# A change to a kernel

A Trainium2 kernel in Tile for eight cores. Each change is traced through the code before it is run; then its result is given, and at the end why.

## The inputs

From the reference program:

~~~python
kernel_name = 'mk_prb_d1_jaxref_r8_3d8673'
~~~

The reference program's inputs, by name, type and shape, before any split over the cores:

~~~text
L0_attn_x: bfloat16 [2, 1024, 256]
L0_attn_qkv_w: bfloat16 [16, 48]
L0_attn_conv_w0: bfloat16 [8, 1, 3, 3]
L0_attn_conv_b0: bfloat16 [8]
L0_attn_conv_w1: bfloat16 [8, 1, 3, 3]
L0_attn_conv_b1: bfloat16 [8]
L0_attn_proj_w: bfloat16 [16, 16]
L0_attn_proj_b: bfloat16 [16]
L0_attn_ln_w: bfloat16 [16]
L0_attn_ln_b: bfloat16 [16]
L0_ffn_gate_weight: bfloat16 [16, 256]
L0_ffn_e_score_correction_bias: bfloat16 [16]
L0_ffn_gate_proj: bfloat16 [16, 176, 256]
L0_ffn_up_proj: bfloat16 [16, 176, 256]
L0_ffn_down_proj: bfloat16 [16, 256, 176]
L0_ffn_shared_gate_w: bfloat16 [352, 256]
L0_ffn_shared_up_w: bfloat16 [352, 256]
L0_ffn_shared_down_w: bfloat16 [256, 352]
~~~

## The kernel

This version passes the check below. Lines that stand in the diff are not repeated here, as marked.

~~~python
# ... lines 1 to 3 stand in the diff
A = mybir.AluOpType
F = mybir.ActivationFunctionType
X = mybir.AxisListType.X
BF = mybir.dt.bfloat16
F32 = mybir.dt.float32
I32 = mybir.dt.int32
ALL = ("core_a", "core_b", "hbm")
def input_shard_spec():
    return {
        "L0_ffn_gate_proj": (ALL, None, None),
# ... lines 14 to 19 stand in the diff
    c["ident"] = np.eye(128)
    c["m8"] = (p[:, None] // 16 == np.arange(8)[None]).astype(float)
    c["mi"] = ((p[:, None] // 8) % 8 == np.arange(8)[None]).astype(float)
    c["ones"] = (p[:, None] // 8 == np.arange(16)[None]).astype(float)
    sh = np.zeros((128, 3, 8))
    for d in range(3):
# ... lines 26 to 55 stand in the diff
    def nosync(later, first):
        tc.add_manual_dep(
            later.ins,
            first.ins.name,
# ... lines 60 to 66 stand in the diff
            return pp.tile(list(shape), dt, name=name, tag="mm", bufs=5)
# ... lines 68 to 74 stand in the diff
        for k in gsrc:
# ... lines 76 to 86 stand in the diff
            SY.dma_start(
                out=dn[:, hh, 0:352].rearrange("p (e i) -> p e i", e=2),
                in_=ins["L0_ffn_down_proj"][:, hh * 128 : hh * 128 + 128, :].rearrange("e h i -> h e i"),
            )
        SY.dma_start(out=xf_[:], in_=xfv[pid // 4, pid % 4])
        for k, (e, s) in gsrc.items():
            SY.dma_start(out=wn[k][0:96, 2, :], in_=ef[k][256:352, :])
            SY.dma_start(out=wn[k][96:128, 2, :], in_=ins[s][bass.ds(pid * 32, 32), :])
        sd = ins["L0_ffn_shared_down_w"].rearrange("(hh p) i -> p hh i", p=128)
        SY.dma_start(out=dn[:, :, 352:384], in_=sd[:, :, bass.ds(pid * 32, 32)])
        for k, (e, s) in gsrc.items():
            SY.dma_start(out=wn[k][0:96, 3, :], in_=ins[s][256:352, :])
        SY.dma_start(out=dn[:, :, 384:480], in_=sd[:, :, 256:352])
# ... lines 100 to 105 stand in the diff
        for i in range(2):
            G.dma_start(
                out=s17[8 * i : 8 * i + 8, 16:25],
                in_=ins[f"L0_attn_conv_w{i}"].rearrange("c o a b -> c (o a b)"),
            )
            G.dma_start(out=s17[8 * i : 8 * i + 8, 25:26], in_=ins[f"L0_attn_conv_b{i}"][:][:, None])
        gw = sb.tile([16, 256], BF, name="gw")
        G.dma_start(out=gw[:], in_=ins["L0_ffn_gate_weight"][:, :])
        rbias = sb.tile([128, 16], BF, name="rbias")
        G.dma_start(out=rbias[:], in_=ins["L0_ffn_e_score_correction_bias"][:][None, :].broadcast_to([128, 16]))
        tiny = C["tiny"].rearrange("p (a e) -> p a e", a=2)
        lnw = sb.tile([128, 16], BF, name="lnw")
# ... lines 118 to 233 stand in the diff
            for i, w in enumerate("gu"):
                for hh in range(2):
                    o = i * 256 + hh * 128
                    T.transpose(pk[:, o : o + 128], wn[w][:, k, hh * 128 : hh * 128 + 128], C["ident"])
# ... lines 238 to 277 stand in the diff
                    for j2 in range(2):
                        jp = jh * 2 + j2
                        T.matmul(
                            p1[:, j2, :],
                            kr[:, n, 2 * jp : 2 * jp + 2].rearrange("p a b c -> p (a b c)"),
                            xt[:, hh, :],
                            start=True,
# ... lines 285 to 333 stand in the diff
        G.tensor_copy(idf[:], C["ident"])
        pxf = psum("pxf", (128, 2, 256))
        for f in range(2):
            for hh in range(2):
                T.transpose(pxf[:, hh, f * 128 : f * 128 + 128], xnf[:, f, hh * 128 : hh * 128 + 128], idf[:])
        xtb = sb.tile([128, 2, 256], BF, name="xtb")
        xtf = sb.tile([128, 2, 256], F32, name="xtf")
        S.copy(xtb[:], pxf[:])
        V.tensor_copy(xtf[:], pxf[:])
        pgw = psum("pgw", (128, 2, 16), BF)
        for hh in range(2):
            T.transpose(pgw[:, hh, :], gw[:, hh * 128 : hh * 128 + 128], C["ident"][0:16, 0:16])
        gwt = sb.tile([128, 2, 16], F32, name="gwt")
        V.tensor_copy(gwt[:], pgw[:])
# ... lines 348 to 356 stand in the diff
        S.activation(sg[:], plg[:], F.Exp, scale=-1.0)
        V.tensor_scalar(sg[:], sg[:], 1.0, None, A.add)
        V.reciprocal(sg[:], sg[:])
        sc = small("scb")
        V.tensor_tensor(sc[:], sg[:], rbias[:, None, :].broadcast_to([128, 2, 16]), A.add)
        s4 = sc[:].rearrange("p f (g e) -> p (f g) e", e=4)
        m2 = small("m2", (128, 8, 2))
        a2 = small("a2", (128, 8, 2))
        V.tensor_tensor(m2[:], s4[:, :, 0:2], s4[:, :, 2:4], A.max)
        V.tensor_tensor(a2[:], s4[:, :, 0:2], s4[:, :, 2:4], A.add)
        gs = small("gs", (128, 8))
        g2 = small("g2", (128, 8))
        V.tensor_tensor(gs[:], m2[:, :, 0], m2[:, :, 1], A.add)
        V.tensor_tensor(g2[:], a2[:, :, 0], a2[:, :, 1], A.max)
        V.tensor_tensor(gs[:], gs[:], g2[:], A.max)
        gv = gs[:].rearrange("p (f g) -> p f g", f=2)
        h1 = small("h1", (128, 2, 2))
        h2 = small("h2", (128, 2, 2))
        V.tensor_tensor(h1[:], gv[:, :, 0:2], gv[:, :, 2:4], A.max)
        V.tensor_tensor(h2[:], gv[:, :, 0:2], gv[:, :, 2:4], A.min)
        t2 = small("t2", (128, 2))
        V.tensor_tensor(t2[:], h1[:, :, 0], h1[:, :, 1], A.min)
        t3 = small("t3", (128, 2))
        V.tensor_tensor(t3[:], h2[:, :, 0], h2[:, :, 1], A.max)
        V.tensor_tensor(t2[:], t2[:], t3[:], A.max)
        gm = small("gm", (128, 2, 4))
        V.tensor_tensor(gm[:], gv, t2[:, :, None].broadcast_to([128, 2, 4]), A.is_ge)
        gme = gm[:].rearrange("p f g -> p (f g)")[:, :, None].broadcast_to([128, 8, 4])
# ... lines 385 to 392 stand in the diff
        top = small("top", (128, 2, 8))
        for f in range(2):
            V.max(top[:, f, :], tmp[:, f, :])
        sel = small("sel")
        V.tensor_tensor(sel[:], tmp[:], top[:, :, 5:6].broadcast_to([128, 2, 16]), A.is_ge)
        V.tensor_tensor(sel[:], sel[:], sg[:], A.mult)
        den = small("den", (128, 2))
        V.tensor_reduce(den[:], sel[:], X, A.add)
        V.tensor_scalar(den[:], den[:], 1e-20, None, A.add)
        V.reciprocal(den[:], den[:])
        comb = small("comb")
        V.scalar_tensor_tensor(comb[:], sel[:], 2.5, den[:, :, None].broadcast_to([128, 2, 16]), A.mult, A.mult)
        pct = psum("pct", (16, 256))
# ... lines 406 to 412 stand in the diff
        cbe = cbdram[0:16, :].rearrange("(r e) t -> e r t", e=2)
        for k, parts in enumerate([[(0, 128, 0)], [(0, 48, 0), (48, 128, 1)], [(0, 96, 1), (96, 128, 2)]]):
# ... lines 415 to 431 stand in the diff
            else:
                nosync(m, first)
# ... lines 434 to 477 stand in the diff
        sq = sb.tile([128, 32, 16], F32, name="sq")
        S.activation(sq[:], attv, F.Square)
# ... lines 480 to 495 stand in the diff
            A.add,
        )
        SY.dma_start(out=zdram[:, :].rearrange("(a p) f -> p a f", p=128), in_=z[:].rearrange("p a c t -> p a (c t)"))
        gz = sb.tile([128, 2, 256], BF, name="gz")
        SY.dma_start(
            out=gz[:].rearrange("p s (v t) -> p (s v) t", v=16),
            in_=zdram[:, :].rearrange("(k sv) (c t) -> c k sv t", k=8, c=16),
        )
        hres = sb.tile([128, 2, 256], F32, name="hres")
        G.tensor_tensor(hres[:], gz[:], xf_[:], A.add)
        pl = psum("pl", (128, 640), BF)
        for i, w in enumerate("gu"):
            for hh in range(2):
                T.transpose(
                    pl[:, i * 192 + hh * 96 : i * 192 + hh * 96 + 96],
                    wn[w][0:96, 3, hh * 128 : hh * 128 + 128],
                    C["ident"][0:96, 0:96],
                )
        for hh in range(2):
            T.transpose(pl[0:96, 384 + hh * 128 : 512 + hh * 128], dn[:, hh, 384:480], C["ident"])
# ... lines 516 to 528 stand in the diff
                    for hh in range(2):
                        if k == "l":
# ... lines 531 to 564 stand in the diff
~~~

## The check

Each version is built for the chip and then run in the instruction-level simulator with its race detector on. The run must end, and the outputs must be finite and agree with the reference within bounds. A version can fail by a data race, a semaphore race, a deadlock, NaN or inf, wrong values, a read of memory that it has not written, or a refusal by the build. The simulator fills memory that was never written with NaN and refuses most reads of bytes that still belong to an earlier tile. Tile gives a tile its slot at its first write; tiles of one tag take their slots in the order in which the code first writes them, while other ready work may be reordered; a deadlock over slots is found when the kernel is built.

## Change 1, to the kernel above

~~~diff
--- before.py
+++ after.py
@@ -1,3 +1,4 @@
+import ml_dtypes
 import numpy as np
 import concourse.bass as bass
 from concourse import mybir
@@ -14,6 +15,12 @@
         "L0_ffn_up_proj": (ALL, None, None),
         "L0_ffn_down_proj": (ALL, None, None),
     }
+def _pack(c):
+    off, o = {}, 0
+    for k, v in c.items():
+        off[k] = (o, v.shape[1])
+        o += v.shape[1]
+    return np.concatenate(list(c.values()), 1).astype(ml_dtypes.bfloat16), off
 def _consts():
     p = np.arange(128)
     c = {}
@@ -26,30 +33,20 @@
         sh[:64, d, :] = (p[:64, None] // 8) == (np.arange(8)[None] + d - 1)
     c["sh"] = sh.reshape(128, 24)
     c["tiny"] = np.tile((np.arange(16) + 1.0) * 1e-30, (128, 2))
-    r16 = np.zeros((128, 128))
-    r16[:16] = p[None, :] % 16 == np.arange(16)[:, None]
-    c["r16"] = r16
-    r8a = np.zeros((128, 128))
-    r8a[:8] = p[None, :] % 8 == np.arange(8)[:, None]
-    r8b = np.zeros((128, 128))
-    r8b[8:16] = p[None, :] % 8 == np.arange(8)[:, None]
-    c["r8a"] = r8a
-    c["r8b"] = r8b
-    off, o = {}, 0
-    for k, v in c.items():
-        off[k] = (o, v.shape[1])
-        o += v.shape[1]
-    return np.concatenate(list(c.values()), 1).astype(np.float32), off
+    d = {}
+    d["r16"] = (p[None, :] % 16 == np.arange(16)[:, None]).astype(float)
+    d["r8a"] = (p[None, :] % 8 == np.arange(16)[:, None]).astype(float)
+    d["r8b"] = (p[None, :] % 8 + 8 == np.arange(16)[:, None]).astype(float)
+    return _pack(c), _pack(d)
 def kernel(tc, ins, outs):
     nc = tc.nc
     V, S, G, T, SY = nc.vector, nc.scalar, nc.gpsimd, nc.tensor, nc.sync
     x = ins["L0_attn_x"]
     out = outs[0]
     GROUPS = [list(range(8))]
-    cnp, coff = _consts()
-    NC_ = cnp.shape[1]
-    import ml_dtypes
-    cdram = nc.inline_tensor(cnp.astype(ml_dtypes.bfloat16), name="kconsts")
+    (cnp, coff), (dnp, doff) = _consts()
+    cdram = nc.inline_tensor(cnp, name="kconsts")
+    ddram = nc.inline_tensor(dnp, name="kselect")
     zdram = nc.dram_tensor("zperm", [256, 256], BF)
     cbdram = nc.dram_tensor("combt", [17, 256], BF)
     pid = nc.partition_id()
@@ -60,7 +57,7 @@
             mybir.DependencyInfo(mybir.DependencyClass.NoSync, mybir.DependencyReason.DATA),
             reason="bank opens first",
         )
-    with tc.sbuf_pool(name="sb", bufs=1) as sb, tc.sbuf_pool(name="wk", bufs=3) as wk, tc.psum_pool(
+    with tc.sbuf_pool(name="sb", bufs=1) as sb, tc.sbuf_pool(name="wk", bufs=4) as wk, tc.psum_pool(
         name="ps", bufs=1
     ) as pp:
         def psum(name, shape=(128, 512), dt=F32):
@@ -68,7 +65,7 @@
         xa = sb.tile([128, 2, 256], BF, name="xa")
         xf_ = sb.tile([128, 2, 256], BF, name="xf")
         xrows = x.rearrange("b h w -> (b h) w")
-        cst = sb.tile([128, NC_], BF, name="cst")
+        cst = sb.tile([128, cnp.shape[1]], BF, name="cst")
         C = {k: cst[:, o : o + n] for k, (o, n) in coff.items()}
         wn = {}
         gsrc = {"g": ("L0_ffn_gate_proj", "L0_ffn_shared_gate_w"), "u": ("L0_ffn_up_proj", "L0_ffn_shared_up_w")}
@@ -76,11 +73,11 @@
             wn[k] = sb.tile([128, 4, 256], BF, name=f"wn{k}")
         dn = sb.tile([128, 2, 480], BF, name="dn")
         ef = {k: ins[e].rearrange("e i h -> (e i) h") for k, (e, s) in gsrc.items()}
-        SY.dma_start(out=cst[:], in_=cdram[:, :])
         xav = xrows.rearrange("(b a k q r) w -> b q a k r w", b=2, a=2, k=4, q=4, r=32)
         xfv = xrows.rearrange("(b p q s) w -> b q p s w", b=2, p=128, q=4, s=2)
         for a in range(2):
-            SY.dma_start(out=xa[:, a, :], in_=xav[pid // 4, pid % 4, a])
+            S.dma_start(out=xa[:, a, :], in_=xav[pid // 4, pid % 4, a])
+        SY.dma_start(out=cst[:], in_=cdram[:, :])
         for k in gsrc:
             SY.dma_start(out=wn[k][:, 0:2, :], in_=ef[k][0:256, :].rearrange("(k p) h -> p k h", p=128))
         for hh in range(2):
@@ -100,6 +97,9 @@
         s17 = sb.tile([17, 26], BF, name="s17")
         V.memset(s17[:], 1.0)
         wq = sb.tile([16, 48], BF, name="wq")
+        sel_ = sb.tile([16, dnp.shape[1]], BF, name="sel_")
+        D = {k: sel_[:, o : o + n] for k, (o, n) in doff.items()}
+        G.dma_start(out=sel_[:], in_=ddram[:, :])
         G.dma_start(out=wq[:], in_=ins["L0_attn_qkv_w"][:, :])
         G.dma_start(out=s17[0:16, 0:16], in_=ins["L0_attn_proj_w"][:, :])
         G.dma_start(out=s17[16:17, 0:16], in_=ins["L0_attn_proj_b"][:][None, :])
@@ -118,116 +118,9 @@
         G.dma_start(out=lnw[:], in_=ins["L0_attn_ln_w"][:][None, :].broadcast_to([128, 16]))
         lnb = sb.tile([128, 16], BF, name="lnb")
         G.dma_start(out=lnb[:], in_=ins["L0_attn_ln_b"][:][None, :].broadcast_to([128, 16]))
-        def rsqrt(v, shape, iters=3):
-            n = "rs%d" % nc_count()
-            yi = sb.tile(shape, I32, name=n + "i")
-            V.tensor_scalar(yi[:], v.bitcast(I32), 1, None, A.logical_shift_right)
-            V.tensor_scalar(yi[:], yi[:], -1.0, float(0x5F3759DF), A.mult, A.add)
-            y = yi[:].bitcast(F32)
-            t = sb.tile(shape, F32, name=n + "t")
-            yo = sb.tile(shape, F32, name=n + "y")
-            for i in range(iters):
-                V.tensor_tensor(t[:], y, y, A.mult)
-                V.scalar_tensor_tensor(t[:], t[:], -0.5, v, A.mult, A.mult)
-                V.scalar_tensor_tensor(yo[:], t[:], 1.5, y, A.add, A.mult)
-                y = yo[:]
-            return y
-        cnt = [0]
-        def nc_count():
-            cnt[0] += 1
-            return cnt[0]
-        def layernorm(src, dst, name):
-            st = sb.tile([128, 2, 6], F32, name=name + "st")
-            mv = sb.tile([128, 2, 2], F32, name=name + "mv")
-            for a in range(2):
-                V.bn_stats(st[:, a, :], src[:, a, :])
-            for a in range(2):
-                V.bn_aggr(mv[:, a, :], st[:, a, :])
-            ve = sb.tile([128, 2], F32, name=name + "ve")
-            V.tensor_scalar(ve[:], mv[:, :, 1], 1e-5, None, A.add)
-            r = rsqrt(ve[:], [128, 2])
-            for a in range(2):
-                V.tensor_scalar(dst[:, a, :], src[:, a, :], mv[:, a, 0:1], r[:, a : a + 1], A.subtract, A.mult)
-        xna = sb.tile([128, 2, 256], BF, name="xna")
-        layernorm(xa, xna, "la")
-        pt = psum("xtp", (128, 2, 256), BF)
-        for a in range(2):
-            for hh in range(2):
-                T.transpose(pt[:, hh, a * 128 : a * 128 + 128], xna[:, a, hh * 128 : hh * 128 + 128], C["ident"])
-        xt = sb.tile([128, 2, 256], BF, name="xt")
-        V.tensor_copy(xt[:], pt[:])
-        pw = psum("pw", (128, 48))
-        T.matmul(pw[:], C["r16"][0:16, :], wq[:], start=True, stop=True)
-        bd = sb.tile([128, 6, 8, 8], BF, name="bd")
-        m8 = C["m8"]
-        wrep = sb.tile([128, 48], BF, name="wrep")
-        S.copy(wrep[:], pw[:])
-        for gi in range(6):
-            V.tensor_tensor(
-                bd[:, gi, :, :],
-                m8[:, :, None].broadcast_to([128, 8, 8]),
-                wrep[:, gi * 8 : gi * 8 + 8][:, None, :].broadcast_to([128, 8, 8]),
-                A.mult,
-            )
-        dup = sb.tile([128, 2, 2, 64], BF, name="dup")
-        for br in range(2):
-            for jj in range(2):
-                G.tensor_copy(dup[:, br, jj, :], bd[:, br].rearrange("p t c -> p (t c)"))
-        kr = sb.tile([128, 2, 8, 8, 8], BF, name="kr")
-        for n, gi in ((0, 2), (1, 4)):
-            V.tensor_copy(kr[:, n], bd[:, gi][:, :, None, :].broadcast_to([128, 8, 8, 8]))
-        msum = sb.tile([17, 1], F32, name="msum")
-        V.tensor_reduce(msum[:], s17[:, 0:16], X, A.add)
-        V.tensor_scalar(msum[:], msum[:], 1.0 / 16, None, A.mult)
-        c17 = sb.tile([17, 25], BF, name="c17")
-        V.tensor_scalar(c17[:, 0:16], s17[:, 0:16], msum[:], None, A.subtract)
-        V.tensor_copy(c17[:, 16:25], s17[:, 16:25])
-        pj = psum("pj", (128, 2, 25))
-        T.matmul(pj[:, 0, :], C["r8a"][0:16, :], c17[0:16, :], start=True, stop=True)
-        T.matmul(pj[:, 1, :], C["r8b"][0:16, :], c17[0:16, :], start=True, stop=True)
-        pjs = sb.tile([128, 2, 25], F32, name="pjs")
-        S.copy(pjs[:], pj[:])
-        pb = sb.tile([128, 2, 8, 16], BF, name="pb")
-        for br in range(2):
-            V.tensor_tensor(
-                pb[:, br],
-                C["mi"][:, :, None].broadcast_to([128, 8, 16]),
-                pjs[:, br, 0:16][:, None, :].broadcast_to([128, 8, 16]),
-                A.mult,
-            )
-        tsh = sb.tile([64, 8], F32, name="tsh")
-        sh = C["sh"].rearrange("p (d i) -> p d i", d=3)
-        V.tensor_scalar(tsh[:], sh[0:64, 0, :], pjs[0:64, 0, 19:20], None, A.mult)
-        for d in (1, 2):
-            V.scalar_tensor_tensor(tsh[:], sh[0:64, d, :], pjs[0:64, 0, 19 + d : 20 + d], tsh[:], A.mult, A.add)
-        cr = sb.tile([64, 4, 128], BF, name="cr")
-        V.tensor_tensor(
-            cr[:, 3, :].rearrange("p (i c) -> p i c", i=8),
-            tsh[:, :, None].broadcast_to([64, 8, 16]),
-            pjs[0:64, 0, 0:16][:, None, :].broadcast_to([64, 8, 16]),
-            A.mult,
-        )
-        for d in range(3):
-            V.tensor_scalar(
-                cr[:, d, :], pb[0:64, 1].rearrange("p i c -> p (i c)"), pjs[0:64, 1, 17 + 3 * d : 18 + 3 * d], None, A.mult
-            )
-        pvt = psum("pvt", (64, 2, 128), BF)
-        for br in range(2):
-            T.transpose(pvt[:, br, :], bd[:, 4 + br].rearrange("p t c -> p (t c)"), C["ident"])
-        vt = sb.tile([64, 2, 128], BF, name="vt")
-        S.copy(vt[:], pvt[:])
-        pwc = psum("pwc", (128, 3, 128))
-        T.matmul(pwc[:, 0, :], vt[:, 1, :], cr[:, 0, :], start=True, stop=True)
-        T.matmul(pwc[:, 1, :], vt[:, 1, :], cr[:, 1, :], start=True, stop=False)
-        T.matmul(pwc[:, 1, :], vt[:, 0, :], cr[:, 3, :], start=False, stop=True)
-        T.matmul(pwc[:, 2, :], vt[:, 1, :], cr[:, 2, :], start=True, stop=True)
-        wc = sb.tile([128, 3, 128], BF, name="wc")
-        S.copy(wc[:], pwc[:])
-        cb = sb.tile([17, 128], BF, name="cb")
-        V.tensor_copy(cb[:], s17[:, 25:26].broadcast_to([17, 128]))
-        pbias = sb.tile([17, 16, 16], BF, name="pbias")
-        V.tensor_copy(pbias[:], c17[:, 0:16][:, None, :].broadcast_to([17, 16, 16]))
-        mine = sb.tile([128, 3, 768], BF, name="mine")
+        eps = sb.tile([128, 1], F32, name="eps")
+        V.memset(eps[:], 1e-5)
+        mine = [sb.tile([128, 768], BF, name=f"mine{k}") for k in range(3)]
         every = [sb.tile([128, 8, 768], BF, name=f"every{k}") for k in range(3)]
         for k in range(3):
             pk = psum(f"wt{k}", (128, 768), BF)
@@ -238,40 +131,87 @@
             for hh in range(2):
                 o = 512 + hh * 128
                 T.transpose(pk[:, o : o + 128], dn[:, hh, k * 128 : k * 128 + 128], C["ident"])
-            if k % 2:
-                V.tensor_copy(mine[:, k, :], pk[:])
-            else:
-                S.copy(mine[:, k, :], pk[:])
+            S.copy(mine[k][:], pk[:])
         with tc.collective(replica_groups=GROUPS, shared_outs=[e[:] for e in every], sems=3) as cc:
             for k in range(3):
                 inc = cc.remote_dma_broadcast_einops(
-                    every[k][:], mine[:, k, :], remote_sem=cc.sems[k], repeat="R p f -> S p R f"
+                    every[k][:], mine[k][:], remote_sem=cc.sems[k], repeat="R p f -> S p R f"
                 )
                 cc.wait_inc(cc.sems[k], inc, acquire=[every[k][:]])
+        def rsqrt(v, shape, name):
+            yi = sb.tile(shape, I32, name=name + "i")
+            V.tensor_scalar(yi[:], v.bitcast(I32), 1, None, A.logical_shift_right)
+            V.tensor_scalar(yi[:], yi[:], -1.0, float(0x5F3759DF), A.mult, A.add)
+            y = yi[:].bitcast(F32)
+            t = sb.tile(shape, F32, name=name + "t")
+            yo = sb.tile(shape, F32, name=name + "y")
+            for i in range(2):
+                V.tensor_tensor(t[:], y, y, A.mult)
+                V.scalar_tensor_tensor(t[:], t[:], -0.5, v, A.mult, A.mult)
+                V.scalar_tensor_tensor(yo[:], t[:], 1.5, y, A.add, A.mult)
+                y = yo[:]
+            return y
+        def layernorm(src, dst, name):
+            st = sb.tile([128, 2, 6], F32, name=name + "st")
+            mv = sb.tile([128, 2, 2], F32, name=name + "mv")
+            for a in range(2):
+                V.bn_stats(st[:, a, :], src[:, a, :])
+                V.bn_aggr(mv[:, a, :], st[:, a, :])
+            r = sb.tile([128, 2], F32, name=name + "r")
+            S.activation(r[:], mv[:, :, 1], F.Ln, bias=eps[:])
+            S.activation(r[:], r[:], F.Exp, scale=-0.5)
+            for a in range(2):
+                V.tensor_scalar(dst[:, a, :], src[:, a, :], mv[:, a, 0:1], r[:, a : a + 1], A.subtract, A.mult)
+        xna = sb.tile([128, 2, 256], BF, name="xna")
+        layernorm(xa, xna, "la")
+        pt = psum("xtp", (128, 2, 256), BF)
+        for a in range(2):
+            for hh in range(2):
+                T.transpose(pt[:, hh, a * 128 : a * 128 + 128], xna[:, a, hh * 128 : hh * 128 + 128], C["ident"])
+        xt = sb.tile([128, 2, 256], BF, name="xt")
+        V.tensor_copy(xt[:], pt[:])
+        pw = psum("pw", (128, 48))
+        T.matmul(pw[:], D["r16"], wq[:], start=True, stop=True)
+        bd = sb.tile([128, 6, 8, 8], BF, name="bd")
+        m8 = C["m8"]
+        wrep = sb.tile([128, 48], BF, name="wrep")
+        V.tensor_copy(wrep[:], pw[:])
+        for gi in (3, 1, 0, 2, 5, 4):
+            V.tensor_tensor(
+                bd[:, gi, :, :],
+                m8[:, :, None].broadcast_to([128, 8, 8]),
+                wrep[:, gi * 8 : gi * 8 + 8][:, None, :].broadcast_to([128, 8, 8]),
+                A.mult,
+            )
+        dup = sb.tile([128, 2, 2, 64], BF, name="dup")
+        for br in (1, 0):
+            V.tensor_copy(dup[:, br], bd[:, br].rearrange("p t c -> p (t c)")[:, None, :].broadcast_to([128, 2, 64]))
+        kr = sb.tile([128, 2, 8, 8, 8], BF, name="kr")
+        for n, gi in ((0, 2), (1, 4)):
+            V.tensor_copy(kr[:, n], bd[:, gi][:, :, None, :].broadcast_to([128, 8, 8, 8]))
         xp = xt[:].rearrange("p hh (g j jj w) -> p hh jj g j w", g=8, j=4, jj=2)
         qs = sb.tile([128, 2, 2, 256], BF, name="qs")
-        for br in range(2):
+        kv2 = sb.tile([128, 2, 2, 128], BF, name="kv2")
+        kv1 = sb.tile([128, 2, 2, 4, 256], BF, name="kv1")
+        def do_q(br):
             pq = psum(f"pq{br}", (128, 2, 256))
             for hh in range(2):
-                T.matmul(
-                    pq[:, hh, :], dup[:, br].rearrange("p a b -> p (a b)"), xt[:, hh, :], start=True, stop=True
-                )
+                T.matmul(pq[:, hh, :], dup[:, br].rearrange("p a b -> p (a b)"), xt[:, hh, :], start=True, stop=True)
             S.copy(qs[:, br], pq[:])
-        kv2 = sb.tile([128, 2, 2, 128], BF, name="kv2")
-        pkv = psum("pkv", (128, 2, 2, 128))
-        for n, gi in ((0, 3), (1, 5)):
-            for hh in range(2):
-                for jj in range(2):
-                    T.matmul(
-                        pkv[jj * 64 : jj * 64 + 64, n, hh, :],
-                        bd[:, gi].rearrange("p t c -> p (t c)"),
-                        xp[:, hh, jj],
-                        start=True,
-                        stop=True,
-                    )
-        S.copy(kv2[:], pkv[:])
-        kv1 = sb.tile([128, 2, 2, 4, 256], BF, name="kv1")
-        for n in range(2):
+        def do_kv2():
+            pkv = psum("pkv", (128, 2, 2, 128))
+            for n, gi in ((0, 3), (1, 5)):
+                for hh in range(2):
+                    for jj in range(2):
+                        T.matmul(
+                            pkv[jj * 64 : jj * 64 + 64, n, hh, :],
+                            bd[:, gi].rearrange("p t c -> p (t c)"),
+                            xp[:, hh, jj],
+                            start=True,
+                            stop=True,
+                        )
+            S.copy(kv2[:], pkv[:])
+        def do_kv1(n):
             for hh in range(2):
                 for jh in range(2):
                     p1 = psum(f"p1_{n}{hh}{jh}", (128, 2, 256))
@@ -285,49 +225,64 @@
                             stop=True,
                         )
                     S.copy(kv1[:, n, hh, jh * 2 : jh * 2 + 2, :], p1[:])
-        prod = [sb.tile([128, 2, 4, 256], BF, name=f"prod{br}") for br in range(2)]
-        def products(n, q, dst):
-            for br in range(2):
-                for hh in range(2):
-                    if br == 0:
-                        V.tensor_tensor(dst[br][:, hh], kv1[:, n, hh], q(br, hh, None), A.mult)
-                    else:
-                        for jp in range(4):
-                            o5 = dst[br][:, hh, jp].rearrange("p (g h w) -> p g h w", g=8, h=8)
-                            k5 = kv2[:, n, hh].rearrange("p (g j w) -> p g j w", g=8, j=4)[:, :, jp, :]
-                            V.tensor_tensor(
-                                o5, k5[:, :, None, :].broadcast_to([128, 8, 8, 4]), q(br, hh, jp), A.mult
-                            )
-        def qq(br, hh, jp):
-            if br == 0:
-                return qs[:, br, hh, :][:, None, :].broadcast_to([128, 4, 256])
-            return qs[:, br, hh, :].rearrange("p (g h w) -> p g h w", g=8, h=8)
-        products(0, qq, prod)
-        ps_s = pp.tile([128, 2, 2, 2, 8, 8], F32, name="ps_s", tag="sc", bufs=1)
-        for br in range(2):
+        prod0 = sb.tile([128, 2, 4, 256], BF, name="prod0")
+        prod1 = sb.tile([128, 4, 2, 256], BF, name="prod1")
+        prv0 = sb.tile([128, 2, 4, 256], BF, name="prv0")
+        prv1 = sb.tile([128, 4, 2, 256], BF, name="prv1")
+        prep0 = sb.tile([128, 2, 4, 256], BF, name="prep0")
+        prep1 = sb.tile([128, 4, 2, 256], BF, name="prep1")
+        def mul1(dst, n, jp, q):
+            V.tensor_tensor(
+                dst[:, jp].rearrange("p hh (g h w) -> p (hh g) h w", g=8, h=8),
+                kv2[:, n].rearrange("p hh (g j w) -> p (hh g) j w", g=8, j=4)[:, :, jp, :][:, :, None, :].broadcast_to(
+                    [128, 16, 8, 4]
+                ),
+                q.rearrange("p hh (g h w) -> p (hh g) h w", g=8, h=8),
+                A.mult,
+            )
+        do_kv2()
+        do_q(1)
+        for jp in range(4):
+            mul1(prod1, 0, jp, qs[:, 1])
+        do_q(0)
+        do_kv1(0)
+        for hh in range(2):
+            V.tensor_tensor(
+                prod0[:, hh], kv1[:, 0, hh], qs[:, 0, hh, :][:, None, :].broadcast_to([128, 4, 256]), A.mult
+            )
+        prb = []
+        for br in (1, 0):
+            ps_s = pp.tile([128, 2, 2, 8, 8], F32, name=f"ps_s{br}", tag="mm", bufs=5)
             for a in range(2):
                 for hh in range(2):
                     for jp in range(4):
+                        pr = prod0[:, hh, jp] if br == 0 else prod1[:, jp, hh]
                         T.matmul(
-                            ps_s[:, br, a, hh, 2 * jp : 2 * jp + 2, :].rearrange("p j i -> p (j i)"),
-                            prod[br][:, hh, jp, a * 128 : a * 128 + 128],
+                            ps_s[:, a, hh, 2 * jp : 2 * jp + 2, :].rearrange("p j i -> p (j i)"),
+                            pr[:, a * 128 : a * 128 + 128],
                             C["ones"],
                             start=True,
                             stop=True,
                         )
-        sv = ps_s[:].rearrange("p b a h j i -> p (b a h) j i")
-        mx = sb.tile([128, 8, 8], F32, name="mx")
-        V.tensor_reduce(mx[:], sv.rearrange("p x j i -> p x i j"), X, A.max)
-        ex = sb.tile([128, 8, 8, 8], F32, name="ex")
-        V.tensor_tensor(ex[:], sv, mx[:, :, None, :].broadcast_to([128, 8, 8, 8]), A.subtract)
-        S.activation(ex[:].rearrange("p a b c -> p (a b c)"), ex[:].rearrange("p a b c -> p (a b c)"), F.Exp, scale=float(8 ** -0.5))
-        sm = sb.tile([128, 8, 8], F32, name="sm")
-        V.tensor_reduce(sm[:], ex[:].rearrange("p x j i -> p x i j"), X, A.add)
-        V.reciprocal(sm[:], sm[:])
-        prb = sb.tile([128, 2, 2, 2, 8, 8], BF, name="prb")
-        V.tensor_tensor(
-            prb[:].rearrange("p b a h j i -> p (b a h) j i"), ex[:], sm[:, :, None, :].broadcast_to([128, 8, 8, 8]), A.mult
-        )
+            sv = ps_s[:].rearrange("p a h j i -> p (a h) j i")
+            mx = sb.tile([128, 4, 8], F32, name=f"mx{br}")
+            V.tensor_reduce(mx[:], sv.rearrange("p x j i -> p x i j"), X, A.max)
+            ex = sb.tile([128, 4, 8, 8], F32, name=f"ex{br}")
+            V.tensor_tensor(ex[:], sv, mx[:, :, None, :].broadcast_to([128, 4, 8, 8]), A.subtract)
+            eb = sb.tile([128, 4, 8, 8], BF, name=f"eb{br}")
+            S.activation(eb[:], ex[:], F.Exp, scale=float(8**-0.5))
+            sm = sb.tile([128, 4, 8], F32, name=f"sm{br}")
+            V.tensor_reduce(sm[:], eb[:].rearrange("p x j i -> p x i j"), X, A.add)
+            rb = sb.tile([128, 4, 8], F32, name=f"rb{br}")
+            V.reciprocal(rb[:], sm[:])
+            pr = sb.tile([128, 2, 2, 8, 8], BF, name=f"prb{br}")
+            V.tensor_tensor(
+                pr[:].rearrange("p a h j i -> p (a h) j i"),
+                eb[:],
+                rb[:, :, None, :].broadcast_to([128, 4, 8, 8]),
+                A.mult,
+            )
+            prb.insert(0, pr)
         xnf = sb.tile([128, 2, 256], F32, name="xnf")
         layernorm(xf_, xnf, "lf")
         idf = sb.tile([128, 128], F32, name="idf")
@@ -348,9 +303,7 @@
         plg = psum("plg", (128, 2, 16))
         for f in range(2):
             for hh in range(2):
-                T.matmul(
-                    plg[:, f, :], xtf[:, hh, f * 128 : f * 128 + 128], gwt[:, hh, :], start=hh == 0, stop=hh == 1
-                )
+                T.matmul(plg[:, f, :], xtf[:, hh, f * 128 : f * 128 + 128], gwt[:, hh, :], start=hh == 0, stop=hh == 1)
         def small(name, shape=(128, 2, 16)):
             return sb.tile(list(shape), F32, name=name)
         sg = small("sg")
@@ -385,8 +338,12 @@
         tmp = small("tmp")
         em = small("em")
         V.scalar_tensor_tensor(
-            em[:].rearrange("p f (g e) -> p (f g) e", e=4), gme, -1.0,
-            tiny.rearrange("p f (g e) -> p (f g) e", e=4), A.add, A.mult
+            em[:].rearrange("p f (g e) -> p (f g) e", e=4),
+            gme,
+            -1.0,
+            tiny.rearrange("p f (g e) -> p (f g) e", e=4),
+            A.add,
+            A.mult,
         )
         V.tensor_tensor(tmp[:].rearrange("p f (g e) -> p (f g) e", e=4), s4, gme, A.mult)
         V.tensor_tensor(tmp[:], tmp[:], em[:], A.add)
@@ -406,7 +363,7 @@
         for f in range(2):
             T.transpose(pct[:, f * 128 : f * 128 + 128], comb[:, f, :], idf[:])
         ct = sb.tile([17, 256], BF, name="ct")
-        V.memset(ct[:], 1.0)
+        G.memset(ct[:], 1.0)
         V.tensor_copy(ct[0:16, :], pct[:])
         SY.dma_start(out=cbdram[:, :], in_=ct[:])
         crep = [sb.tile([128, 8, 256], BF, name=f"crep{k}") for k in range(3)]
@@ -415,17 +372,73 @@
             for lo, hi, e in parts:
                 src = cbe[e : e + 1] if e < 2 else cbdram[16:17, :][:, None, :].broadcast_to([1, 8, 256])
                 SY.dma_start(out=crep[k][lo:hi], in_=src.broadcast_to([hi - lo, 8, 256]))
-        att = pp.tile([128, 2, 256], F32, name="att", tag="att", bufs=1)
+        msum = sb.tile([17, 1], F32, name="msum")
+        V.tensor_reduce(msum[:], s17[:, 0:16], X, A.add)
+        V.tensor_scalar(msum[:], msum[:], 1.0 / 16, None, A.mult)
+        c17 = sb.tile([17, 25], BF, name="c17")
+        V.tensor_scalar(c17[:, 0:16], s17[:, 0:16], msum[:], None, A.subtract)
+        V.tensor_copy(c17[:, 16:25], s17[:, 16:25])
+        pj = psum("pj", (128, 2, 25))
+        T.matmul(pj[:, 0, :], D["r8a"], c17[0:16, :], start=True, stop=True)
+        T.matmul(pj[:, 1, :], D["r8b"], c17[0:16, :], start=True, stop=True)
+        pjs = sb.tile([128, 2, 25], F32, name="pjs")
+        S.copy(pjs[:], pj[:])
+        pb = sb.tile([128, 2, 8, 16], BF, name="pb")
+        for br in range(2):
+            V.tensor_tensor(
+                pb[:, br],
+                C["mi"][:, :, None].broadcast_to([128, 8, 16]),
+                pjs[:, br, 0:16][:, None, :].broadcast_to([128, 8, 16]),
+                A.mult,
+            )
+        tsh = sb.tile([64, 8], F32, name="tsh")
+        sh = C["sh"].rearrange("p (d i) -> p d i", d=3)
+        V.tensor_scalar(tsh[:], sh[0:64, 0, :], pjs[0:64, 0, 19:20], None, A.mult)
+        for d in (1, 2):
+            V.scalar_tensor_tensor(tsh[:], sh[0:64, d, :], pjs[0:64, 0, 19 + d : 20 + d], tsh[:], A.mult, A.add)
+        cr = sb.tile([64, 4, 128], BF, name="cr")
+        V.tensor_tensor(
+            cr[:, 3, :].rearrange("p (i c) -> p i c", i=8),
+            tsh[:, :, None].broadcast_to([64, 8, 16]),
+            pjs[0:64, 0, 0:16][:, None, :].broadcast_to([64, 8, 16]),
+            A.mult,
+        )
+        for d in range(3):
+            V.tensor_scalar(
+                cr[:, d, :], pb[0:64, 1].rearrange("p i c -> p (i c)"), pjs[0:64, 1, 17 + 3 * d : 18 + 3 * d], None, A.mult
+            )
+        pvt = psum("pvt", (64, 2, 128), BF)
+        for br in range(2):
+            T.transpose(pvt[:, br, :], bd[:, 4 + br].rearrange("p t c -> p (t c)"), C["ident"])
+        vt = sb.tile([64, 2, 128], BF, name="vt")
+        S.copy(vt[:], pvt[:])
+        pwc = psum("pwc", (128, 3, 128))
+        T.matmul(pwc[:, 0, :], vt[:, 1, :], cr[:, 0, :], start=True, stop=True)
+        T.matmul(pwc[:, 1, :], vt[:, 1, :], cr[:, 1, :], start=True, stop=False)
+        T.matmul(pwc[:, 1, :], vt[:, 0, :], cr[:, 3, :], start=False, stop=True)
+        T.matmul(pwc[:, 2, :], vt[:, 1, :], cr[:, 2, :], start=True, stop=True)
+        wc = sb.tile([128, 3, 128], BF, name="wc")
+        S.copy(wc[:], pwc[:])
+        cb = sb.tile([17, 128], BF, name="cb")
+        V.tensor_copy(cb[:], s17[:, 25:26].broadcast_to([17, 128]))
+        pbias = sb.tile([17, 16, 16], BF, name="pbias")
+        V.tensor_copy(pbias[:], c17[:, 0:16][:, None, :].broadcast_to([17, 16, 16]))
+        do_kv1(1)
         xs = sb.tile([128, 2, 2, 256], BF, name="xs")
         xg = xt[:].rearrange("p hh (g r) -> p (hh g) r", g=8)
         G.memset(xs[:].rearrange("p a hh t -> p (a hh t)"), 0.0)
         G.tensor_copy(xs[:, 0].rearrange("p hh (g r) -> p (hh g) r", g=8)[:, :, 4:32], xg[:, :, 0:28])
         G.tensor_copy(xs[:, 1].rearrange("p hh (g r) -> p (hh g) r", g=8)[:, :, 0:28], xg[:, :, 4:32])
+        att = pp.tile([128, 2, 256], F32, name="att", tag="att", bufs=1)
         first = None
         for a in range(2):
             m = T.matmul(
-                att[:, a, :], cb[:], pbias[:].rearrange("p t c -> p (t c)"),
-                start=a == 0, stop=False, skip_group_check=True,
+                att[:, a, :],
+                cb[:],
+                pbias[:].rearrange("p t c -> p (t c)"),
+                start=a == 0,
+                stop=False,
+                skip_group_check=True,
             )
             if first is None:
                 first = m
@@ -434,44 +447,45 @@
             for hh in range(2):
                 o = att[:, a, hh * 128 : hh * 128 + 128]
                 for d, src in ((1, xt[:]), (0, xs[:, 0]), (2, xs[:, 1])):
-                    T.matmul(o, src[:, hh, a * 128 : a * 128 + 128], wc[:, d, :], start=False, stop=False, skip_group_check=True)
-        prod2 = [sb.tile([128, 2, 4, 256], BF, name=f"prodv{br}") for br in range(2)]
-        prep = [sb.tile([128, 2, 4, 256], BF, name=f"prep{br}") for br in range(2)]
-        pex = sb.tile([128, 2, 2, 2, 8, 8, 8], BF, name="pex")
-        V.tensor_copy(
-            pex[:].rearrange("p b a h j i c -> p (b a h j i) c"),
-            prb[:].rearrange("p b a h j i -> p (b a h j i)")[:, :, None].broadcast_to([128, 512, 8]),
-        )
-        for br in range(2):
-            for hh in range(2):
-                for jh in range(2):
-                    p2 = psum(f"p2_{br}{hh}{jh}", (128, 2, 256))
-                    for j2 in range(2):
-                        jp = jh * 2 + j2
-                        for a in range(2):
-                            T.matmul(
-                                p2[:, j2, a * 128 : a * 128 + 128],
-                                pex[:, br, a, hh, 2 * jp : 2 * jp + 2].rearrange("p j i c -> p (j i c)"),
-                                C["ident"],
-                                start=True,
-                                stop=True,
-                            )
-                    S.copy(prep[br][:, hh, jh * 2 : jh * 2 + 2, :], p2[:])
-        def qp(br, hh, jp):
-            if br == 0:
-                return prep[br][:, hh]
-            return prep[br][:, hh, jp].rearrange("p (g h w) -> p g h w", g=8, h=8)
-        products(1, qp, prod2)
-        for a in range(2):
-            for br in range(2):
+                    T.matmul(
+                        o, src[:, hh, a * 128 : a * 128 + 128], wc[:, d, :], start=False, stop=False, skip_group_check=True
+                    )
+        for br in (1, 0):
+            for u in range(4):
+                p2 = psum(f"p2_{br}{u}", (128, 2, 256))
+                for v in range(2):
+                    jp, hh = (u, v) if br == 1 else ((u % 2) * 2 + v, u // 2)
+                    for a in range(2):
+                        T.matmul(
+                            p2[:, v, a * 128 : a * 128 + 128],
+                            prb[br][:, a, hh, 2 * jp : 2 * jp + 2, :, None].broadcast_to([128, 2, 8, 8]),
+                            C["ident"],
+                            start=True,
+                            stop=True,
+                        )
+                if br == 1:
+                    S.copy(prep1[:, u], p2[:])
+                    mul1(prv1, 1, u, prep1[:, u])
+                else:
+                    hh, jh = u // 2, u % 2
+                    S.copy(prep0[:, hh, jh * 2 : jh * 2 + 2, :], p2[:])
+                    V.tensor_tensor(
+                        prv0[:, hh, jh * 2 : jh * 2 + 2, :],
+                        kv1[:, 1, hh, jh * 2 : jh * 2 + 2, :],
+                        prep0[:, hh, jh * 2 : jh * 2 + 2, :],
+                        A.mult,
+                    )
+        for br in (1, 0):
+            for a in range(2):
                 for hh in range(2):
                     for jp in range(4):
+                        pr = prv0[:, hh, jp] if br == 0 else prv1[:, jp, hh]
                         T.matmul(
                             att[:, a, hh * 128 : hh * 128 + 128],
-                            prod2[br][:, hh, jp, a * 128 : a * 128 + 128],
+                            pr[:, a * 128 : a * 128 + 128],
                             pb[:, br].rearrange("p i c -> p (i c)"),
                             start=False,
-                            stop=(br == 1 and jp == 3 and hh == 1),
+                            stop=(br == 0 and jp == 3 and hh == 1),
                             skip_group_check=True,
                         )
         attv = att[:].rearrange("p a (t c) -> p (a t) c", c=16)
@@ -480,16 +494,16 @@
         ss = sb.tile([128, 32], F32, name="ss")
         V.tensor_reduce(ss[:], sq[:], X, A.add)
         V.tensor_scalar(ss[:], ss[:], 1.0 / 16, 1e-5, A.mult, A.add)
-        rr = rsqrt(ss[:], [128, 32])
+        rr = rsqrt(ss[:], [128, 32], "rs")
         yn = sb.tile([128, 32, 16], F32, name="yn")
         V.tensor_tensor(yn[:], attv, rr[:, :, None].broadcast_to([128, 32, 16]), A.mult)
         xb_ = sb.tile([128, 32, 16], F32, name="xb")
         G.tensor_tensor(
             xb_[:], xna[:].rearrange("p a (t c) -> p (a t) c", c=16), lnb[:, None, :].broadcast_to([128, 32, 16]), A.add
         )
-        V.tensor_tensor(yn[:], yn[:], lnw[:, None, :].broadcast_to([128, 32, 16]), A.mult)
+        G.tensor_tensor(yn[:], yn[:], lnw[:, None, :].broadcast_to([128, 32, 16]), A.mult)
         z = sb.tile([128, 2, 16, 16], BF, name="z")
-        V.tensor_tensor(
+        G.tensor_tensor(
             z[:].rearrange("p a c t -> p a t c"),
             yn[:].rearrange("p (a t) c -> p a t c", a=2),
             xb_[:].rearrange("p (a t) c -> p a t c", a=2),
@@ -516,13 +530,28 @@
         wl = sb.tile([128, 640], BF, name="wl")
         V.tensor_copy(wl[:, 0:384], pl[:, 0:384])
         V.tensor_copy(wl[0:96, 384:640], pl[0:96, 384:640])
-        acc = pp.tile([128, 2, 256], F32, name="acc", tag="acc", bufs=1)
-        units = [("l", None)] + [(k, r) for k in range(3) for r in range(0, 8, 2)]
-        first = None
-        for ui, (k, r) in enumerate(units):
-            pg = psum(f"pg{ui}", (128, 2, 256))
-            pu = psum(f"pu{ui}", (128, 2, 256))
-            n = 1 if k == "l" else 2
+        acc = [pp.tile([128, 256], F32, name=f"acc{f}", tag=f"acc{f}", bufs=1) for f in range(2)]
+        began = [False, False]
+        units = [("l", 0, 1, 0, 256)]
+        units += [(k, r, 2, 0, 256) for k in range(2) for r in range(0, 8, 2)]
+        units += [(2, r, 4, f * 128, f * 128 + 128) for f in range(2) for r in (0, 4)]
+        res = [sb.tile([128, 256], BF, name=f"res{f}") for f in range(2)]
+        allr = [sb.tile([128, 8, 256], BF, name=f"allr{f}") for f in range(2)]
+        ov = out.rearrange("b (p q s) w -> s p (b q) w", q=4, s=2) if False else out.rearrange(
+            "b (p q s) w -> s p b q w", q=4, s=2
+        )
+        def finish(f):
+            V.tensor_tensor(res[f][:], acc[f][:], hres[:, f, :], A.add)
+            with tc.collective(replica_groups=GROUPS, shared_outs=[allr[f][:]], sems=1) as cc:
+                inc = cc.remote_dma_broadcast_einops(
+                    allr[f][:], res[f][:], remote_sem=cc.sems[0], repeat="R p f -> S p R f"
+                )
+                cc.wait_inc(cc.sems[0], inc, acquire=[allr[f][:]])
+            SY.dma_start(out=ov[f], in_=allr[f][:].rearrange("p (b q) w -> p b q w", b=2))
+        for ui, (k, r, n, lo, hi) in enumerate(units):
+            w_ = hi - lo
+            pg = psum(f"pg{ui}", (128, n, w_))
+            pu = psum(f"pu{ui}", (128, n, w_))
             m = 96 if k == "l" else 128
             for i, dst in ((0, pg), (1, pu)):
                 for t in range(n):
@@ -531,34 +560,27 @@
                             w = wl[:, i * 192 + hh * 96 : i * 192 + hh * 96 + 96]
                         else:
                             w = every[k][:, r + t, i * 256 + hh * 128 : i * 256 + hh * 128 + 128]
-                        T.matmul(dst[0:m, t, :], w, xtb[:, hh, :], start=hh == 0, stop=hh == 1)
-            si = wk.tile([128, 2, 256], BF, name="si")
-            S.activation(si[0:m, 0:n], pg[0:m, 0:n], F.Silu)
-            it = wk.tile([128, 2, 256], BF, name="it")
-            V.tensor_tensor(it[0:m, 0:n], si[0:m, 0:n], pu[0:m, 0:n], A.mult)
+                        T.matmul(dst[0:m, t, :], w, xtb[:, hh, lo:hi], start=hh == 0, stop=hh == 1)
+            si = wk.tile([128, n, w_], BF, name=f"si{ui}", tag="si", bufs=4)
+            S.activation(si[0:m], pg[0:m], F.Silu)
+            it = wk.tile([128, n, w_], BF, name=f"it{ui}", tag="it", bufs=10)
+            V.tensor_tensor(it[0:m], si[0:m], pu[0:m], A.mult)
             if k != "l":
-                V.tensor_tensor(it[:], it[:], crep[k][:, r : r + 2, :], A.mult)
-            for t in range(n):
-                for f in range(2):
+                V.tensor_tensor(it[:], it[:], crep[k][:, r : r + n, lo:hi], A.mult)
+            for f in range(2):
+                if not (lo <= f * 128 < hi):
+                    continue
+                for t in range(n):
                     w = wl[0:96, 384:640] if k == "l" else every[k][:, r + t, 512:768]
-                    mm = T.matmul(
-                        acc[:, f, :], it[0:m, t, f * 128 : f * 128 + 128], w,
-                        start=first is None, stop=(ui == len(units) - 1 and t == n - 1), skip_group_check=True,
+                    last = k == 2 and r + t == 7
+                    T.matmul(
+                        acc[f][:],
+                        it[0:m, t, f * 128 - lo : f * 128 - lo + 128],
+                        w,
+                        start=not began[f],
+                        stop=last,
+                        skip_group_check=True,
                     )
-                    if first is None:
-                        first = mm
-                    elif ui == 0:
-                        nosync(mm, first)
-        res = sb.tile([128, 2, 256], BF, name="res")
-        V.tensor_tensor(res[:], acc[:], hres[:], A.add)
-        allr = sb.tile([128, 8, 512], BF, name="allr")
-        with tc.collective(replica_groups=GROUPS, shared_outs=[allr[:]], sems=1) as cc:
-            inc = cc.remote_dma_broadcast_einops(
-                allr[:], res[:].rearrange("p f w -> p (f w)"), remote_sem=cc.sems[0], repeat="R p f -> S p R f"
-            )
-            cc.wait_inc(cc.sems[0], inc, acquire=[allr[:]])
-        ov = out.rearrange("b (p qs) w -> p b (qs w)", qs=8)
-        for b in range(2):
-            (SY if b else S).dma_start(
-                out=ov[:, b, :], in_=allr[:, b * 4 : b * 4 + 4, :].rearrange("p q f -> p (q f)")
-            )
+                    began[f] = True
+            if k == 2 and r == 4:
+                finish(0 if lo == 0 else 1)
~~~

### Trace

1. In diff order:
 - Constants split into `_pack(c)` (`cst`, 128 partitions) and `_pack(d)` (`sel_`, 16 partitions, 384 columns), with two inline DRAM tensors.
 - `wk` goes to bufs=4, and the `xa` loads move to the ACT queue.
 - The preparation block is removed and partly re-entered later; `eps` is added.
 - `mine` becomes three tiles, and the first collective moves up.
 - `rsqrt` runs two iterations, and `layernorm` uses Ln and Exp.
 - `dup`, `kr`, `do_q`, `do_kv2`, `do_kv1`, `mul1`, `prod0/1`, `prv0/1` and `prep0/1` are new or reordered.
 - Scores become one `ps_s` per branch in tag `mm`; tag `sc` goes.
 - `ct` memset and two late multiplies/adds move to GpSimd.
 - `pex` goes; a broadcast of `prb` becomes the stationary operand.
 - `acc` becomes two tiles, the units are reshaped, and `finish(f)` runs one collective and one output DMA per half.

2. Constants. `d["r16"]` compares `p[None, :] % 16` with `np.arange(16)[:, None]`, giving (16,128). Row 0 has ones at p = 0, 16, up to 112. `r8a` has rows 0..7 live and 8..15 zero, since p%8 never exceeds 7. `r8b` has rows 8..15 live, as the old blocks did. Offsets are 0, 128, 256 of 384. `D["r16"]` against `wq` [16,48] gives K=16, M=128, N=48. `sel_` is written by `G.dma_start(out=sel_[:], in_=ddram[:, :])` before `pw` reads it. Every old `C["r16"]`, `C["r8a"]` and `C["r8b"]` use is replaced.

3. PSUM banks. Before: mm 5, sc 1, att 1, acc 1, total 8. After: mm 5, att 1, acc0 1, acc1 1, total 8. The largest mm tiles, (128,2,256) fp32, (128,4,128) fp32 and pkv's (128,2,2,128) fp32, are 2048 bytes each. `ps_s` holds 256 fp32, 1024 bytes. All fit one bank.

4. Does moving `ps_s` into `mm` close a slot cycle? From pkv to ps_s0, the first writes run pkv, pq1, pq0, four p1, ps_s1, ps_s0. Each earlier one is freed by an `S.copy` that follows it. `ps_s1` is freed after `mx` and `ex` read it, needing only `prod1` and `C["ones"]`. No release needs a later mm tile. In the units, pg and pu take two of five slots; their readers `si` and `it` come before the next pair. `it` slots are freed by the acc matmuls of their own unit, so 10 buffers cannot lock.

5. Branch order. `prb.insert(0, pr)` runs for br=1 then br=0, leaving prb[0] for br 0 and prb[1] for br 1. The name `pr` is the operand in the matmul loop and is rebound to a tile only afterwards.

6. `mul1`. For jp=0, `dst[:, 0]` is [128,2,256] viewed as [128,16,8,4]. hh stride 256 equals 8 groups of 32, so the merge is valid. In `kv2[:, n]` hh stride 128 equals 8 groups of 16. The slice jp gives [128,16,4], broadcast to [128,16,8,4]. All jp 0..3 are written before the br=1 score matmuls read `prod1[:, jp, hh]`. `prod0` is written for hh 0 and 1 after `do_kv1(0)`.

7. Probability expansion. For br=1, u=0, v=1: jp=0, hh=1, and p2[:,1,:] goes to prep1[:,0,1], matching `prv1[:, jp, hh]`. For br=0, u=3, v=1: jp=3, hh=1, and the store goes to prep0[:,1,2:4]. The last trip agrees with `kv1[:, 1, hh, 2:4]`, which `do_kv1(1)` has filled.

8. Is the stationary `prb[br][:, a, hh, 2 * jp : 2 * jp + 2, :, None].broadcast_to([128, 2, 8, 8])` legal? Dim 0 is the partitions; later dims are steps 8, 1, 0 along the row, with 128 columns in all. The Trainium skill states that operands are a start address plus step/count pairs in up to four dims, and this one has that form. A zero step on the weight side is not addressed there, so builder acceptance stays a moderate risk, though nothing printed refuses it. The values equal those of the old `pex`.

9. Accumulation bits. `att` keeps start on the first matmul only, with `nosync` on the second. Each `acc[f]` has its own bank; unit l starts it over M=128 and all 256 columns, then `began[f]` is True. Every later matmul writes the same full region, so the overlap orders them. In pg, t=1's start clears bits only after t=0's pair finished; no accumulation is cut.

10. Units. l: n=1, w_=256, m=96. Middle (1,0,2,0,256): crep[1][:,0:2,0:256] matches `it`. Last (2,4,4,128,256): `lo <= f*128 < hi` is true only for f=1, and the slice is 0:128 of `it`. stop falls at r+t=7. `finish(0)` follows the f=0, r=4 unit, after all of acc0's contributions; `finish(1)` ends the loop. Each acc gets 1+16+8 matmuls, covering all 24 (k, rank) pairs and l.

11. Output mapping. Old: out row = p*8 + q*2 + s from allr[p, b*4+q, s]. New: `"b (p q s) w -> s p b q w"`, with ov[f] taking s=f and source R=(b q). The halves cover disjoint rows. The DMA has four dims with contiguous w of 256.

12. Collectives. All cores issue the same three in the same order, each wait behind its own sends. `every[k]` is acquired before unit reads, and `allr[f]` before the output DMA. The two halves have separate `allr` and `res` tiles, so no source is overwritten in flight. Allocation of `cc.sems` is inside unprinted code, and no printed line shares one.

13. Layernorm. `S.activation(r[:], mv[:, :, 1], F.Ln, bias=eps[:])` then Exp with scale −0.5 gives (var+1e-5)^−0.5. `eps` is memset first. The Trainium skill measures Exp at up to 165 ULP, about 2e-5 relative, a per-row common scale. Only a near tie in routing could move. Two Newton steps leave about 5e-6.

14. Engines. The new GpSimd operands `ct`, `yn`, `lnw`, `z` are all SBUF. `ct` is memset whole before `V.tensor_copy(ct[0:16, :], pct[:])`. `eb` is bf16 but its sum goes to fp32 `sm`. `S.dma_start(... xav[pid // 4, pid % 4, a])` uses `pid` from `nc.partition_id()` on ACT; nothing printed ties it to SY.

15. Space. Removed: `pex` 2 KiB, and `ex` is halved per branch. Added: `sel_` 768 bytes and `it`/`si` up to 14 KiB in all. The known tiles stay well below the limit.

16. No printed line leads to a failure. The riskiest new access is the zero-step stationary read of `prb`, closed by its partition-first shape of 128 columns; the ACT-queue use of `pid` is next. The forecast is a pass, with residual risk of a refusal by the build.

Verdict before the run: it passes the check (chance of passing: 74 in 100).

### Result

The version was refused by the build.

~~~text
AssertionError: matmul: the stationary operand (lhsT) lowers to [[256, 128], [1, 16], [0, 8]], which must be a [K, M] pattern with exactly one free dimension (got 3 dims including the partition dim); slice or rearrange lhsT so its free dims merge (the compiler back end: "RHS AP can only have one free dimension")
~~~

## Trying a fix

The build refuses a stationary operand that lowers to `[[256, 128], [1, 16], [0, 8]]`. A `prb` tile row is 2*2*8*8 = 256 elements over 128 partitions. The slice `2 * jp : 2 * jp + 2` with all eight `i` merges into 16 elements of step 1, and `broadcast_to([128, 2, 8, 8])` adds eight repeats of step 0. Steps 1 and 0 cannot merge, so two free dimensions remain where one is allowed. The change set this off by removing `pex` and giving the view of `prb[br]` to `T.matmul`. A repair can supply 128 columns laid out in SBUF in the order (j, i, c). A broadcast copy per branch does so and keeps the split branches and the new loop. The other printed stationary operands are plain slices or contiguous merges.

~~~diff
--- before.py
+++ after.py
@@ -452,4 +452,9 @@
                     )
         for br in (1, 0):
+            pex = sb.tile([128, 2, 2, 8, 8, 8], BF, name=f"pex{br}")
+            V.tensor_copy(
+                pex[:].rearrange("p a h j i c -> p (a h j i) c"),
+                prb[br][:].rearrange("p a h j i -> p (a h j i)")[:, :, None].broadcast_to([128, 256, 8]),
+            )
             for u in range(4):
                 p2 = psum(f"p2_{br}{u}", (128, 2, 256))
@@ -459,5 +464,5 @@
                         T.matmul(
                             p2[:, v, a * 128 : a * 128 + 128],
-                            prb[br][:, a, hh, 2 * jp : 2 * jp + 2, :, None].broadcast_to([128, 2, 8, 8]),
+                            pex[:, a, hh, 2 * jp : 2 * jp + 2].rearrange("p j i c -> p (j i c)"),
                             C["ident"],
                             start=True,
~~~

Each stationary operand becomes 128 contiguous elements of `pex`, which merge into one free dimension with the same values. The two tiles add 4 KiB each; the printed tiles then come to about 170 KiB per partition, below about 208 KiB. No PSUM slot is added. What remains is a fault that the refusal hid: the ACT-queue load with `pid`, the GpSimd write of `z`, or the three collectives. A pass is more likely than not. Chance of passing: 77 in 100.

The patched version was refused by the build.

~~~text
ValueError: Unable to balance aps with more than 3 dims for APs out and allr0_635 with shapes [128, 2, 4, 256] and [128, 8, 1, 256]; aps [[2048, 128], [262144, 2], [512, 4], [1, 256]] and [[2048, 128], [256, 8], [1, 1], [1, 256]]
Generated at kernel.py:555
ant_traceback:   File "test.py", line 546, in test_kernel
_ret = kernel(tc, ins, outs)
File "kernel.py", line 591, in kernel
finish(0 if lo == 0 else 1)
File "kernel.py", line 555, in finish
SY.dma_start(out=ov[f], in_=allr[f][:].rearrange("p (b q) w -> p b q w", b=2))
I-860:  SP DMACopy wait:S[DMAHOSTGEN1_88]>=32 wait:S[collective_3_88]>=16 out=[sym_ap(out)] in=[sym_ap(allr0_635)] queue=qSPDynamicHW mode=Copy oob_is_err=True cce_op=AluOpType.bypass single_packet=False ant_dge_precooked=False  update:S[DMAHW0_88]+=16 layer=timed_kernel
~~~

### A second try, on top of the first

The first fault is gone: the trace of the build now reaches `finish`, after the `pex` loop. A second fault, hidden by the first, shows. The output DMA pairs `ov[f]`, steps `[2048, 128], [262144, 2], [512, 4], [1, 256]`, with `allr0`. On the output side batch b steps 262144 and q steps 512; four steps of 512 make 2048, so b and q do not merge, and w covers only 256 of each 512. Four dims remain, and the balancer takes three. The old code sent one DMA per `b`, with `(qs w)` merged; the change put both batches into one DMA. A repair has to supply at most three dims per DMA. One DMA per batch fixes b and leaves p, q, w on both sides, while each half keeps its own collective and store. The other printed DMAs of the change have at most three dims.

~~~diff
--- before.py
+++ after.py
@@ -553,5 +553,6 @@
                 )
                 cc.wait_inc(cc.sems[0], inc, acquire=[allr[f][:]])
-            SY.dma_start(out=ov[f], in_=allr[f][:].rearrange("p (b q) w -> p b q w", b=2))
+            for b in range(2):
+                SY.dma_start(out=ov[f, :, b], in_=allr[f][:, b * 4 : b * 4 + 4, :])
         for ui, (k, r, n, lo, hi) in enumerate(units):
             w_ = hi - lo
~~~

For each b both sides are [128, 4, 256], with steps 2048, 512, 1 and 2048, 256, 1, so three dims balance. Rank b*4+q goes to batch b, row p*8+q*2+f, as before, and the four DMAs write disjoint rows. Each reads `allr[f]` after the acquired count. The build has now got as far as this store; races and values remain untested, chiefly the three collectives. Chance of passing: 77 in 100.

The patched version passed the check.

The run confirms that both refusals are gone and that slots, races and values pass; the patched version was not run on a chip. The patch cures both faults for the check. It gives up part of the change: the written-out copy returns, as a 4 KiB `pex` tile and a VectorE copy per branch, and each `finish(f)` issues two output DMAs where the change had one. The split branches stay, and so does the one collective per half-result. The first try's figure of about 170 KiB is a little high: the printed tile shapes sum to about 163 KiB per partition.

## Why change 1 failed

Outside DoubleRow mode, a stationary operand must be a [K, M] pattern whose free dims merge into one; the build's message states this rule. Before the change, `pex` wrote the repetition out, so its slice was contiguous. The second message gives its own rule: a DMA is balanced over at most three dims, partitions included. The old store met it through its loop over `b` and the merged `(qs w)`.

On a chip. The build refuses this version, so no program exists and nothing reaches a chip.

The trace in hindsight. Step 8 stopped at the right operand and kept builder acceptance as a moderate risk, but argued from "this one has that form", the general encoding of start address and step/count pairs in up to four dims. The stationary side has a narrower rule. Its "steps 8, 1, 0" also left two mergeable dims unmerged. Step 16 then gave "its partition-first shape of 128 columns" as closing the risk, although a column count says nothing about the number of free dims. The removed `pex` with its `p (j i c)` view was the printed hint.

Step 11 mapped the rows correctly and even wrote "The DMA has four dims with contiguous w of 256", but took contiguity as enough and did not ask whether any of the four merge. That was the second refusal. The `pid` load on ACT, which step 16 ranked next, passed in the patched version.

Step 15 miscounts the space. The old `pex` of `[128, 2, 2, 2, 8, 8, 8]` in bf16 is 4096 elements, 8 KiB per partition and not 2 KiB. `ex` is halved per branch, but its two tiles together take as much as the old one. The slip over `pex` errs on the safe side, and space refused nothing.

To carry over. When a change gives a matmul's `lhsT` a new view, such as a broadcast in place of a written-out copy, merge its free dims by step and count and check that, outside DoubleRow mode, exactly one remains; a step-0 dim beside a stepped one does not merge. Do the same merge on both sides of each new DMA, and check that at most three dims are left.
